# Retuned prologue: LayerNorm pipeline buffering and unrolling on ScalarE, rescaling schedule in the Sturm recurrence, GpSimd ordering, and the eigenbasis tail on TensorE and VectorE

A Trainium2 kernel in raw Bass, reviewed for correctness before it was run.

## The reference

~~~python
import numpy as np
import jax
import jax.numpy as jnp
def _softmax(x, axis=-1):
    return jax.nn.softmax(x, axis=axis)
def _gelu(x):
    return jax.nn.gelu(x, approximate=True)
def _silu(x):
    return jax.nn.silu(x)
def _sigmoid(x):
    return jax.nn.sigmoid(x)
def _layernorm(x, axis=-1, eps=1e-5):
    m = jnp.mean(x, axis=axis, keepdims=True)
    v = jnp.var(x, axis=axis, keepdims=True)
    return (x - m) / jnp.sqrt(v + eps)
def _scatter_add(tgt, idx, src, axis=0):
    return tgt.at[idx].add(src)
def _segment_sum(src, seg, n):
    return jax.ops.segment_sum(src, seg, n)
kernel_name = 'mk_adj_preln_d1_adj_1024_3eb9f1'
def setup_inputs(seed: int = 0):
    np.random.seed(seed)
    _w = jnp.asarray
    def _rec_inputs():
        import jax
        import jax.numpy as jnp
        _gk = jax.random.key(seed)
        x = -7.135e-05 + 1 * jax.random.normal(jax.random.fold_in(_gk, 1), (128, 120, 1024), jnp.float32)
        _w = (1.0 + jnp.arange(120, dtype=jnp.float32)) ** -0.5
        _w = _w / _w.mean()
        _pij = jnp.clip(0.0666667 * _w[:, None] * _w[None, :], 0.0, 1.0)
        _a = jax.random.uniform(jax.random.fold_in(_gk, 2), (120, 120)) < _pij
        _a = jnp.logical_or(_a, jnp.swapaxes(_a, -1, -2))
        _af = _a.astype(jnp.float32)
        _d = jnp.maximum(_af.sum(-1), 1.0) ** -0.5
        _af = _af * _d[..., :, None] * _d[..., None, :]
        adj = _af
        return x, adj
    x, adj = _rec_inputs()
    def _L0_gnn_setup():
        import jax, jax.numpy as jnp
        import numpy as np
        B, N, D_IN, HID, D_OUT = (64, 120, 1024, 128, 1024)
        BN_EPS = 1e-05
        def _pw_conv(x, w, b):
            return jnp.einsum('bcl,oc->bol', x, w) + b[None, :, None]
        def _maxpool2(x):
            Bx, C, L = x.shape
            return x.reshape(Bx, C, L // 2, 2).max(axis=-1)
        key = jax.random.key(seed)
        ks = jax.random.split(key, 12)
        feats = jax.random.normal(ks[0], (B, N, D_IN), jnp.float32)
        R = jax.random.uniform(ks[1], (N, N), jnp.float32)
        A = 0.5 * (R + R.T) * (1.0 - jnp.eye(N, dtype=jnp.float32))
        s = lambda fan: 1.0 / np.sqrt(fan)
        return {'features': feats, 'A': A, 'W1': jax.random.normal(ks[2], (D_IN, HID), jnp.float32) * s(D_IN), 'b1': jnp.zeros((HID,), jnp.float32), 'W2': jax.random.normal(ks[3], (HID, D_OUT), jnp.float32) * s(HID), 'b2': jnp.zeros((D_OUT,), jnp.float32), 'g_w': jax.random.normal(ks[4], (HID, N), jnp.float32) * s(N), 'g_b': jnp.zeros((HID,), jnp.float32), 'th_w': jax.random.normal(ks[5], (HID, N), jnp.float32) * s(N), 'th_b': jnp.zeros((HID,), jnp.float32), 'ph_w': jax.random.normal(ks[6], (HID, N), jnp.float32) * s(N), 'ph_b': jnp.zeros((HID,), jnp.float32), 'wo_w': jax.random.normal(ks[7], (N, HID), jnp.float32) * s(HID), 'wo_b': jnp.zeros((N,), jnp.float32), 'bn_gamma': jax.random.normal(ks[8], (N,), jnp.float32), 'bn_beta': jnp.zeros((N,), jnp.float32), 'bn_mean': jnp.zeros((N,), jnp.float32), 'bn_var': jnp.ones((N,), jnp.float32)}
    _L0_gnn_all = _L0_gnn_setup()
    _L0_gnn_in = {k: v for k, v in _L0_gnn_all.items() if k in ('W1', 'b1', 'W2', 'b2', 'g_w', 'g_b', 'th_w', 'th_b', 'ph_w', 'ph_b', 'wo_w', 'wo_b', 'bn_gamma', 'bn_beta', 'bn_mean', 'bn_var', )}
    del _L0_gnn_all
    return {
        "x": x,
        "adj": adj,
        "L0_gnn_W1": _L0_gnn_in["W1"],
        "L0_gnn_b1": _L0_gnn_in["b1"],
        "L0_gnn_W2": _L0_gnn_in["W2"],
        "L0_gnn_b2": _L0_gnn_in["b2"],
        "L0_gnn_g_w": _L0_gnn_in["g_w"],
        "L0_gnn_g_b": _L0_gnn_in["g_b"],
        "L0_gnn_th_w": _L0_gnn_in["th_w"],
        "L0_gnn_th_b": _L0_gnn_in["th_b"],
        "L0_gnn_ph_w": _L0_gnn_in["ph_w"],
        "L0_gnn_ph_b": _L0_gnn_in["ph_b"],
        "L0_gnn_wo_w": _L0_gnn_in["wo_w"],
        "L0_gnn_wo_b": _L0_gnn_in["wo_b"],
        "L0_gnn_bn_gamma": _L0_gnn_in["bn_gamma"],
        "L0_gnn_bn_beta": _L0_gnn_in["bn_beta"],
        "L0_gnn_bn_mean": _L0_gnn_in["bn_mean"],
        "L0_gnn_bn_var": _L0_gnn_in["bn_var"],
    }
def reference(x, adj, L0_gnn_W1, L0_gnn_b1, L0_gnn_W2, L0_gnn_b2, L0_gnn_g_w, L0_gnn_g_b, L0_gnn_th_w, L0_gnn_th_b, L0_gnn_ph_w, L0_gnn_ph_b, L0_gnn_wo_w, L0_gnn_wo_b, L0_gnn_bn_gamma, L0_gnn_bn_beta, L0_gnn_bn_mean, L0_gnn_bn_var):
    import jax
    import jax.numpy as jnp
    def _L0_gnn_ref(features, A, W1, b1, W2, b2, g_w, g_b, th_w, th_b, ph_w, ph_b, wo_w, wo_b, bn_gamma, bn_beta, bn_mean, bn_var):
        import jax, jax.numpy as jnp
        import numpy as np
        B, N, D_IN, HID, D_OUT = (64, 120, 1024, 128, 1024)
        BN_EPS = 1e-05
        def _pw_conv(x, w, b):
            return jnp.einsum('bcl,oc->bol', x, w) + b[None, :, None]
        def _maxpool2(x):
            Bx, C, L = x.shape
            return x.reshape(Bx, C, L // 2, 2).max(axis=-1)
        degv = A.sum(axis=0) + A.sum(axis=1) - jnp.diagonal(A)
        dinv = jax.lax.stop_gradient(degv ** (-0.5))
        Lap = jnp.diag(degv) - A
        Ln = dinv[:, None] * Lap * dinv[None, :]
        _, U = jnp.linalg.eigh(Ln)
        agg = jnp.einsum('vn,bvd->bnd', U, features)
        h = jax.nn.relu(agg @ W1 + b1)
        out = h @ W2 + b2
        x = out
        g_x = _maxpool2(_pw_conv(x, g_w, g_b)).transpose(0, 2, 1)
        theta_x = _pw_conv(x, th_w, th_b).transpose(0, 2, 1)
        phi_x = _maxpool2(_pw_conv(x, ph_w, ph_b))
        f = jnp.einsum('blc,bcm->blm', theta_x, phi_x)
        f_div_C = jax.nn.softmax(f, axis=-1)
        y = jnp.einsum('blm,bmc->blc', f_div_C, g_x).transpose(0, 2, 1)
        w_y = _pw_conv(y, wo_w, wo_b)
        inv_std = (bn_var + BN_EPS) ** (-0.5)
        w_y = (w_y - bn_mean[None, :, None]) * (inv_std * bn_gamma)[None, :, None] + bn_beta[None, :, None]
        z = w_y + x
        return jnp.einsum('nv,bvd->bnd', U, z) + z
    h = jnp.maximum(_layernorm(x, axis=-1), 0.0)
    x = x + _L0_gnn_ref(h, adj, L0_gnn_W1, L0_gnn_b1, L0_gnn_W2, L0_gnn_b2, L0_gnn_g_w, L0_gnn_g_b, L0_gnn_th_w, L0_gnn_th_b, L0_gnn_ph_w, L0_gnn_ph_b, L0_gnn_wo_w, L0_gnn_wo_b, L0_gnn_bn_gamma, L0_gnn_bn_beta, L0_gnn_bn_mean, L0_gnn_bn_var)
    return x
_drawn_inputs = setup_inputs
def setup_inputs(seed=0):
    import zlib
    import numpy as np
    out = dict(_drawn_inputs(seed))
    spreads = {'L0_gnn_b1': (0.0, 0.1),
     'L0_gnn_b2': (0.0, 0.1),
     'L0_gnn_g_b': (0.0, 0.1),
     'L0_gnn_th_b': (0.0, 0.1),
     'L0_gnn_ph_b': (0.0, 0.1),
     'L0_gnn_wo_b': (0.0, 0.1),
     'L0_gnn_bn_beta': (0.0, 0.1),
     'L0_gnn_bn_mean': (0.0, 0.1),
     'L0_gnn_bn_var': (1.0, 0.2)}
    factors = {}
    for name, (base, spread) in spreads.items():
        noise = np.random.default_rng([zlib.crc32(name.encode()), seed]).standard_normal(out[name].shape)
        drawn = base * np.exp(spread * noise) if base else spread * noise
        out[name] = jnp.asarray(drawn.astype(out[name].dtype))
    for name, factor in factors.items():
        out[name] = (out[name] * factor).astype(out[name].dtype)
    return out
~~~

## The kernel before

This version passed the check below.

Parts that the change does not touch are left out, as marked.

~~~python
from contextlib import ExitStack
import concourse.bass as bass
from concourse import mybir
F32 = mybir.dt.float32
F32R = mybir.dt.float32r
BF16 = mybir.dt.bfloat16
ALU = mybir.AluOpType
ACT = mybir.ActivationFunctionType
AX = mybir.AxisListType
B, N, D, H = 128, 120, 1024, 128
M = D // 2
LN_EPS = 1e-5
BN_EPS = 1e-5
TINY = 1e-30
KC = D // 128
STEPS = N - 2
K = 24
SWEEPS = 2
SEG = 10
NSEG = N // SEG
HALF = N // 2
CUT = 15
NA = N + 2
NM = N + 3
NO = N + 1
OPS = 2 * H + NO
CH = D // 128
EIG_TOL = 8.0 * 2.0 ** -24
def build(nc, x, adj, W1, b1, W2, b2, g_w, g_b, th_w, th_b, ph_w, ph_b, wo_w, wo_b,
          bn_gamma, bn_beta, bn_mean, bn_var, out):
    ctx = ExitStack()
    with ctx:
        def sb(name, shape, dt=F32, where=ctx):
            return where.enter_context(nc.sbuf_tensor(name, shape, dt))
        def pb(name, shape, where=ctx):
            return where.enter_context(nc.psum_tensor(name, shape, F32))
        def sem(name):
            return ctx.enter_context(nc.semaphore(name))
# ... lines 39 to 58 left out
        r_dram = nc.dram_tensor("r_dram", (2, D), F32)
        early = ExitStack()
        with early:
            def eb(name, shape, dt=F32):
                return sb(name, shape, dt, early)
            xin = eb("xin", [N, 2, D])
            frelu = eb("frelu", [N, 2, D])
            junkx = eb("junkx", [N, D], BF16)
            fT = eb("fT", [128, 2, KC * N])
            W1s = eb("W1s", [128, KC, H])
            lns = eb("lns", [N, 2, 1])
            QA = eb("QA", [N, 2 * N])
            strict = eb("strict", [N, N])
            sub = eb("sub", [N, N])
            ones = eb("ones", [N, N])
            XI = eb("XI", [N, N + 32])
# ... lines 75 to 85 left out
            LA = eb("LA", [N, 2 * N])
            DE = eb("DE", [N, 2 * N])
            EB = eb("EB", [N, N + 1])
            AE = eb("AE", [N, N + 1])
            E2 = eb("E2", [N, N + 1])
            DP = eb("DP", [N, N, 2])
            E2P = eb("E2P", [N, N + 1, 2])
            RAD = eb("RAD", [N, 2, N])
# ... lines 94 to 96 left out
            X = eb("X", [N, K])
            SA = eb("SA", [N, HALF + 1, 2, K])
            SP = eb("SP", [N, HALF + 1, 2, K])
            ST = eb("ST", [N, 2, K])
            SM = eb("SM", [N, 2, 2, K])
            SW = eb("SW", [N, 2, 2])
            SR = eb("SR", [N, 2, K])
            kg = eb("kg", [N, K])
            jrow = eb("jrow", [N, N])
            MJ = eb("MJ", [N, N])
            CNT = eb("CNT", [N, K])
            CMP = eb("CMP", [N, K])
            AV = eb("AV", [N, N + 1, 2])
            QV = eb("QV", [N, N + 1, 2])
            RF = eb("RF", [N, N, 2])
            G = eb("G", [N, N])
            OH = eb("OH", [N, N])
            CM = eb("CM", [N, N + 1])
            FO = eb("FO", [N, N])
            FOr = eb("FOr", [N, N])
            LF = eb("LF", [N, N])
            LB = eb("LB", [N, N])
            ZF = eb("ZF", [N, N])
            ZB = eb("ZB", [N, N])
            Z = eb("Z", [N, N])
            SQZ = eb("SQZ", [N, N])
            CT = eb("CT", [N, 4, 7])
            BK = eb("BK", [N, 16])
            VT = MJ
            PB = SP[:, 0:12, :, :].rearrange("p s e k -> p (s e k)").rearrange("p (i g e b) -> p i g e b", i=SEG + 2, g=NSEG, b=2)
            PW = SA[:, 0:11, :, :].rearrange("p s e k -> p (s e k)").rearrange("p (i g e b) -> p i g e b", i=SEG + 1, g=NSEG, b=2)
            MG = SA[:, 12:14, :, :].rearrange("p s e k -> p (s e k)").rearrange("p (r g e b) -> p r g e b", r=2, g=NSEG, b=2)
            PC = SA[:, 14, :, :].rearrange("p e k -> p (e k)").rearrange("p (g e b) -> p g e b", g=NSEG, b=2)
            PX = SA[:, 15, 0, 0:8].rearrange("p (e r b) -> p e r b", e=2, r=2)
            PM = SA[:, 15, 1, 0:24]
            PS = SA[:, 16:22, :, :].rearrange("p s e k -> p (s e k)")[:, 0:264].rearrange("p (i g e) -> p i g e", i=SEG + 1, g=NSEG)
            PD = SA[:, 22:27, :, :].rearrange("p s e k -> p (s e k)").rearrange("p (i g e) -> p i g e", i=SEG, g=NSEG)
# ... lines 134 to 136 left out
            IA = eb("IA", [N, NA])
# ... lines 138 to 261 left out
        SLOTS = B + 5
# ... lines 263 to 331 left out
        def _(pool):
# ... lines 333 to 349 left out
            pool.affine_select(out=sub[:, :], in_=sub[:, :], compare_op=ALU.not_equal, fill=1.0,
                               base=-1, pattern=[[-1, N]], channel_multiplier=1).then_inc(consts, 1)
            pool.wait_ge(dve_out, 1)
            pool.tensor_tensor(colA[:, 6:7], colA[:, 5:6], colA[:, 10:11], ALU.pow).then_inc(pool_out, 1)
            for t, v in ((srow, 0.0), (EB, 0.0), (CM, 0.0), (Uaug, 1.0), (Cop, 0.0), (IA, 0.0), (X, 0.0)):
# ... lines 355 to 357 left out
            def fill(k):
                if k == 1:
# ... lines 360 to 362 left out
                    pool.wait_ge(b2_split, 1)
                    pool.tensor_tensor(b2lo[:, :], b2f[:, :], b2hi[:, :].bitcast(F32), ALU.subtract).then_inc(b2_split, 1)
                if k == 2:
                    chain(pool.iota(kk[:, :], pattern=[[1, K]], base=1, channel_multiplier=0, allow_small_or_imprecise_dtypes=True))
# ... lines 367 to 389 left out
            def masked(level):
# ... lines 391 to 393 left out
                else:
                    pool.wait_ge(wy_ps, WY_P(level - 1))
                chain(pool.memset(wyL, 0.0))
                view = lambda t: t.rearrange("p (b c) -> p b c", c=2 * size)[:, :, size:2 * size]
                chain(pool.affine_select(out=view(wyL), in_=view(wyG), compare_op=ALU.is_ge, fill=0.0, base=0,
                                         pattern=[[-2 * size, blocks], [0, size]], channel_multiplier=1))
                pool.affine_select(out=view(wyL), in_=view(wyL), compare_op=ALU.is_ge, fill=0.0, base=size - 1,
                                   pattern=[[2 * size, blocks], [0, size]], channel_multiplier=-1).then_inc(wy_mask, 1)
            for level in range(7):
                masked(level)
            def rstds(a, z):
                pool.wait_ge(sq_done, z)
                chain(pool.tensor_scalar(rstd[0:N, a:z], rstd[0:N, a:z], 1.0 / D, LN_EPS, ALU.mult, ALU.add))
                pool.tensor_tensor(rstd[0:N, a:z], rstd[0:N, a:z], colA[:, 10:11].to_broadcast([N, z - a]),
                                   ALU.pow).then_inc(rstd_done, 1)
            rstds(0, B // 2)
            pool.wait_ge(dve_out, 5)
            pool.tensor_tensor(pv[:, 6:7], pv[:, 5:6], colA[:, 10:11], ALU.pow).then_inc(pool_out, 1)
            pool.wait_ge(dve_out, 6)
            pool.tensor_tensor(colA[:, 8:9], colA[:, 7:8], colA[:, 10:11], ALU.pow).then_inc(pool_out, 1)
            pool.wait_ge(wy_ps, WY_P(7) + 1)
            pool.memset(xt[0:1, :, :], 0.0).then_inc(xt_free, 1)
            rstds(B // 2, B)
            pool.wait_ge(rstd_done, 2)
            pool.wait_ge(setup_done, 1)
            def fetch(b, par):
                late(pool, h_ps, b - 1)
                pool.tensor_tensor(pst[0:NO, par, :], P1[0:NO, bass.ds(b * H, H)],
                                   rstd[0:NO, bass.ds(b, 1)].to_broadcast([NO, H]), ALU.mult).then_inc(pst_sb, 1)
            def spill(b, c):
                pool.wait_ge(phi_sb, b * CH + c + 1)
                pool.tensor_tensor(p_lo[:, c % 4, :], p[:, c % 4, :], p_hi[:, c % 4, :].bitcast(F32),
                                   ALU.subtract).then_inc(plo_sb, 1)
            def finish(b, par, j):
                f = slice(j * 512, (j + 1) * 512)
# ... lines 429 to 437 left out
                    if c >= POOL_FINISH and runs(b - 1):
                        finish(b - 1, 1 - par, c - POOL_FINISH)
            periods(pool, turn)
        @block.scalar
        def _(act):
            def b_sum(s, par):
                act.wait_ge(x_in[par], s * 8 + 16 - 8 * par)
                act.activation(junkx[:, :], xin[:, par, :], ACT.Copy, scale=-1.0 / D,
                               accum_out=lns[:, par, 0:1]).then_inc(mean_done, 1)
            def b_relu(s, par):
                act.wait_ge(mean_done, s + 1)
                late(act, tr_done, s - 1)
                act.activation(frelu[:, par, :], xin[:, par, :], ACT.Relu, bias=lns[:, par, 0:1]).then_inc(relu_done, 1)
            def b_sq(s, par):
                act.wait_ge(mean_done, s + 1)
                act.activation(junkx[:, :], xin[:, par, :], ACT.Square, bias=lns[:, par, 0:1],
                               accum_out=rstd[0:N, bass.ds(s, 1)]).then_inc(sq_done, 1)
            def b_ft(s, par):
                act.wait_ge(tr_done, s + 1)
                late(act, w1_done, s - 1)
                for j in range(2):
                    last = act.activation(fT[:, par, j * 4 * N:(j + 1) * 4 * N], ps_T[par][:, j, 0:4 * N], ACT.Copy)
                last.then_inc(ft_done, 1)
            def b_p1(s, par):
                act.wait_ge(w1_done, s + 1)
                act.activation(P1[0:N, bass.ds(s * H, H)], ps_m[par][0:N, 0:H], ACT.Copy).then_inc(p1_done, 1)
            def slot(k, par):
                fixed = isinstance(k, int)
                if not fixed or k < B:
                    b_relu(k, par)
                    b_sq(k, par)
                if not fixed or 0 <= k - 2 < B:
                    b_ft(k - 2, par)
                if not fixed or k + 1 < B:
                    act.wait_ge(sq_done, k + 1)
                    b_sum(k + 1, 1 - par)
                if not fixed or 0 <= k - 4 < B:
                    b_p1(k - 4, par)
            act.wait_ge(consts, 1)
            b_sum(0, 0)
            def keep(*copies):
                for out, in_, scale in copies:
                    act.activation(out, in_, ACT.Copy, scale=scale).then_inc(wy_sb, 1)
            def factor(i):
                if i == 0:
                    return
                if i == 1:
                    act.wait_ge(wy_ps, WY_T)
                    keep((wyC[:, 0:N], ps_V[:, 0:N], 1.0), (scol[:, :], ps_V[:, 384:385], -0.5))
                elif i == 2:
                    act.wait_ge(wy_ps, WY_T + 1)
                    act.wait_ge(wy_sb, 2)
                    keep((wyG, ps_V[:, 0:128], 1.0), (wyS[:, 0:N], wyC[:, 0:N], scol[:, 0:1]))
                elif i < 17:
                    level, late_half = (i - 3) // 2, (i - 3) % 2
                    if not late_half:
                        act.wait_ge(wy_ps, WY_P(level))
                        keep((wyP, ps_V[:, 0:128], scol[:, 0:1]))
                    else:
                        act.wait_ge(wy_ps, WY_P(level) + 1)
                        keep((wyX, ps_V[:, 128:256], 1.0), (wyY, ps_V[:, 256:384], 1.0))
                elif i == 17:
                    act.wait_ge(wy_ps, WY_P(7))
                    keep((wyM[:, 0:N], ps_V[:, 0:N], 1.0))
                else:
                    act.wait_ge(wy_ps, WY_P(7) + 1)
                    keep((QA[:, N:2 * N], ps_V[0:N, 128:128 + N], 1.0))
            for k in range(4):
                slot(k, k % 2)
            rounds(act, 4, WY_SLOT, slot)
            for k in range(WY_SLOT, B + 4):
                slot(k, k % 2)
                if k < WY_SLOT + WY_STEPS:
                    factor(k - WY_SLOT)
            act.wait_ge(setup_done, 1)
            def head(b, par, piece):
                if piece == "h":
                    act.wait_ge(h_ps, b + 1)
                    late(act, o_ps, b * 2)
                    act.activation(hT_hi[:, :], ps_M[BANK["h"]][:, 0:N], ACT.Relu).then_inc(hhi_sb, 1)
                if piece in ("o0", "o1"):
# ... lines 519 to 522 left out
                    late(act, res_ps, b * 2 - 3 + j)
                    act.activation(o_hi[0:N, par, f], ps_M[BANK[piece]][0:N, :], ACT.Copy).then_inc(ohi_sb, 1)
                if piece == "ph":
                    act.wait_ge(phmax_sb, b * 2 + 2)
                    late(act, Q_ps, b)
                    act.activation(ph_hi[:, :], phf[:, :], ACT.Copy).then_inc(phhi_sb, 1)
                if piece == "Q":
                    act.wait_ge(Q_ps, b + 1)
                    late(act, E_ps, b * CH - CH)
                    act.activation(Q_hi[0:NA, par, :], ps_M[BANK["Q"]][0:NA, :], ACT.Copy).then_inc(Qhi_sb, 1)
                if piece == "v":
                    act.wait_ge(v_ps, b + 1)
                    late(act, O_ps, b * CH - CH)
                    act.activation(v_hi[:, par, :, 1:NO], ps_M[BANK["v"]][:, 0:4 * N].rearrange("p (m n) -> p m n", n=N),
                                   ACT.Copy).then_inc(vhi_sb, 1)
                if piece in ("m0", "m1"):
                    j = int(piece[1])
                    act.wait_ge(mt_ps, b * 2 + 1 + j)
                    late(act, mrow_in[j], b * 16)
                    act.activation(mrow[:, j, :], ps_S[MBANK[j]][0:4, 0:128], ACT.Copy).then_inc(mrow_sb, 1)
                if piece in ("O0", "O1"):
                    j = int(piece[1])
                    act.wait_ge(O_ps, b * CH + 4 + 4 * j)
                    late(act, o_out[par], (b - par) * 8)
                    act.activation(y[:, par, j * 512:(j + 1) * 512], ps_O[j][0:NO, :], ACT.Copy).then_inc(O_sb, 1)
            def expo(b, c):
                act.wait_ge(E_ps, b * CH + c + 1)
                late(act, plo_sb, b * CH + c - 3)
                act.activation(p[:, c % 4, :], ps_E[c % 2][:, :], ACT.Exp).then_inc(p_sb, 1)
            def lead(b, c):
                act.wait_ge(p_sb, b * CH + c + 1)
                late(act, O_ps, b * CH + c - 3)
                act.activation(p_hi[:, c % 4, :], p[:, c % 4, :], ACT.Copy).then_inc(phi_sb, 1)
            def turn(b, par):
                for c in range(CH):
# ... lines 558 to 563 left out
        def _(pe):
            mm = nc.tensor.matmul
            pe.wait_ge(consts, 1)
            pe.wait_ge(adj_in, 16)
            mm(ps_up[0:N, 0:1], LA[:, 0:N], ones[:, 0:1], start=True, stop=True).then_inc(pe_out, 1)
            pe.wait_ge(dve_out, 2)
            nc.tensor.transpose(ps_up[0:N, 0:N], LA[:, N:2 * N], ident[0:N, 0:N]).then_inc(pe_out, 1)
            pe.wait_ge(dve_out, 3)
            nc.tensor.transpose(ps_up[0:N, 0:N], LA[:, 0:N], ident[0:N, 0:N]).then_inc(pe_out, 1)
            def transposes(s, quarter):
                par = s % 2
# ... lines 575 to 580 left out
                if quarter == 3:
                    last.then_inc(tr_done, 1)
            def product(s, c):
                par = s % 2
                if c == 0:
                    pe.wait_ge(ft_done, s + 1)
                    late(pe, p1_done, s - 1)
                last = mm(ps_m[par][0:N, 0:H], fT[:, par, c * N:(c + 1) * N], W1s[:, c, :],
                          start=(c == 0), stop=(c == KC - 1))
                if c == KC - 1:
                    last.then_inc(w1_done, 1)
            def norm_piece(i):
                t, j = i // UNITS, i % UNITS
                if j < 4 and t < B:
# ... lines 595 to 597 left out
            def reflect(k, placed, wanted):
                L = N - k
# ... lines 600 to 602 left out
                pe.wait_ge(xcol_ready, k + 1)
                mm(ps_V[0:33, 0:L], XI[:, k + 1:k + 34], QA[:, par * N + k:par * N + N], start=True, stop=True).then_inc(ry_ready, 1)
                behind = max(placed, wanted - LN_BEHIND)
                for i in range(placed, behind):
# ... lines 607 to 609 left out
                mm(ps_up[0:N, 0:L + 1], cu, zs[:, N - 1:N + L], start=True, stop=False)
                mm(ps_up[0:N, 0:L + 1], zs[:, N - k:2 * N - k], cs[:, par, N - 1:N + L], start=False, stop=True).then_inc(up_ready, 1)
                for i in range(behind, wanted):
                    norm_piece(i)
# ... lines 614 to 619 left out
            def factor(i):
                if i == 0:
                    pe.wait_ge(c_kept, STEPS)
                    nc.tensor.transpose(ps_V[:, 0:N], wyCT[0:N, :], ident[0:N, 0:N])
                    pe.wait_ge(a_ready, STEPS + 1)
                    mm(ps_V[:, 384:385], srow[:, :], ones[0:1, 0:1], start=True, stop=True).then_inc(wy_ps, 1)
                elif i == 1:
                    pe.wait_ge(wy_sb, 2)
                    mm(ps_V[:, 0:128], wyCT[0:N, :], wyCT[0:N, :], start=True, stop=True).then_inc(wy_ps, 1)
                elif i < 16:
                    level, late_half = (i - 2) // 2, (i - 2) % 2
                    x = wyX if level else ident[:, :]
                    y = wyY if level else ident[:, :]
                    if not late_half:
                        pe.wait_ge(wy_mask, level + 1)
                        pe.wait_ge(wy_sb, WY_G + 1 + 3 * level)
                        mm(ps_V[:, 0:128], wyL, x, start=True, stop=True).then_inc(wy_ps, 1)
                    else:
                        pe.wait_ge(wy_sb, WY_G + 2 + 3 * level)
                        mm(ps_V[:, 128:256], ident[:, :], x, start=True, stop=False)
                        mm(ps_V[:, 128:256], y, wyP, start=False, stop=True)
                        mm(ps_V[:, 256:384], ident[:, :], y, start=True, stop=False)
                        mm(ps_V[:, 256:384], wyP, y, start=False, stop=True).then_inc(wy_ps, 1)
                elif i == 16:
                    pe.wait_ge(wy_sb, WY_G + 1 + 21)
                    mm(ps_V[:, 0:N], wyY, wyS[:, 0:N], start=True, stop=True).then_inc(wy_ps, 1)
                else:
                    pe.wait_ge(wy_sb, WY_G + 2 + 21)
                    mm(ps_V[0:N, 128:128 + N], ident[0:N, 0:N], ident[0:N, 0:N], start=True, stop=False)
                    mm(ps_V[0:N, 128:128 + N], wyC[:, 0:N], wyM[:, 0:N], start=False, stop=True).then_inc(wy_ps, 1)
            pe.wait_ge(dve_out, 4)
            mm(ps_up[0:N, 0:2 * N], ones[:, :], LA[:, :], start=True, stop=True).then_inc(pe_out, 1)
            def basis(i):
                if i == 0:
                    pe.wait_ge(dve_out, 7)
                    nc.tensor.transpose(ps_up[0:N, 0:N], Z[:, :], ident[0:N, 0:N]).then_inc(pe_out, 1)
                elif i == 1:
                    pe.wait_ge(wy_sb, WY_G + 3 + 21)
                    pe.wait_ge(dve_out, 8)
                    mm(ps_up[0:N, 0:N], QA[:, N:2 * N], VT[:, :], start=True, stop=True)
                    mm(ps_up[0:N, N:2 * N], VT[:, :], QA[:, N:2 * N], start=True, stop=True).then_inc(pe_out, 1)
                else:
                    pe.wait_ge(dve_out, 9)
                    mm(ps_up[:, 0:N], wos[:, :], Cop[0:N, 2 * H + 1:OPS], start=True, stop=True)
                    mm(ps_up[0:NA, 2 * N:3 * N], IA[:, :], Cop[0:N, 2 * H + 1:OPS], start=True, stop=True).then_inc(pe_out, 1)
            for i in range(done, (B + 2) * UNITS):
                if i % UNITS == 0 and 0 <= i // UNITS - WY_SLOT - 1 < WY_STEPS - 1:
                    factor(i // UNITS - WY_SLOT - 1)
                if i == GRID_AT * UNITS:
                    pe.wait_ge(wn_ready, 1)
                    for j in range(1, 3):
                        nc.tensor.transpose(ps_up[0:NA, H + j * H:2 * H + j * H], wn[:, j, :], ident[:, :])
                    pe.wait_ge(grid_below, 1)
                    mm(ps_up[0:N, 0:1], MJ[:, :], ones[:, 0:1], start=True, stop=True).then_inc(grid_count, 1)
                norm_piece(i)
                if (i + 1) % UNITS == 0 and (i + 1) // UNITS - TAIL_AT in range(3):
                    basis((i + 1) // UNITS - TAIL_AT)
            pe.wait_ge(setup_done, 1)
            def three(dst, whi, wlo, mhi, mlo, start, stop):
                mm(dst, whi, mhi, start=start, stop=False)
                mm(dst, wlo, mhi, start=False, stop=False)
                return mm(dst, whi, mlo, start=False, stop=stop)
            def head(b, par, piece):
# ... lines 683 to 685 left out
                if piece == "h":
# ... lines 687 to 689 left out
                    late(pe, xr_sb, b * 2 - 2)
                    mm(ps_M[BANK["h"]][:, 0:N], pst[0:NO, par, :], Uaug[0:NO, :], start=True, stop=True).then_inc(h_ps, 1)
                if piece in ("o0", "o1"):
                    j = int(piece[1])
# ... lines 694 to 696 left out
                    if j == 0:
                        late(pe, Qlo_sb, b)
                    three(ps_M[BANK[piece]][0:N, :], hT_hi[:, :], hT_lo[:, :], W2hi[:, f], W2lo[:, f], True, True).then_inc(o_ps, 1)
                if piece in ("ph0", "ph1"):
                    j = int(piece[2])
# ... lines 702 to 714 left out
                if piece in ("res0", "res1"):
# ... lines 716 to 720 left out
                    else:
                        late(pe, gmax_sb, upto(b * 2 + 4, 2 * B))
                        if isinstance(b, int):
                            late(pe, xr_sb, b * 2 + 1)
                    halves(ps_M[BANK[piece]][0:NO, :], 2 * H, OPS, j).then_inc(res_ps, 1)
                if piece == "Q":
                    pe.wait_ge(phhi_sb, b + 1)
# ... lines 728 to 730 left out
                if piece == "v":
# ... lines 732 to 734 left out
                    for m in range(4):
                        last = mm(ps_M[BANK["v"]][:, m * N:(m + 1) * N], gf[:, m * 128:(m + 1) * 128], WcT[:, :],
                                  start=True, stop=True)
                    last.then_inc(v_ps, 1)
                if piece[0] == "c":
                    c = int(piece[1])
# ... lines 741 to 791 left out
        def _(dve):
# ... lines 793 to 807 left out
            T = dve.tensor_tensor
            TS = dve.tensor_scalar
            STT = dve.scalar_tensor_tensor
# ... lines 811 to 853 left out
            def reflect(k):
                L = N - k
# ... lines 856 to 894 left out
                dve.wait_ge(a_ready, k + 1)
                T(QA[:, then + k:then + N], QA[:, now + k:now + N], ps_up[0:N, 1:L + 1], ALU.add).then_inc(a_ready, 1)
                if k + 1 < STEPS:
                    sign()
                dve.tensor_copy(wyCT[0:N, k:k + 1], ps_up[0:N, 0:1]).then_inc(c_kept, 1)
            for k in range(STEPS):
                reflect(k)
            dve.wait_ge(a_ready, STEPS + 1)
            need(did(dve.tensor_copy(QA[:, 0:STEPS:2], QA[:, N:N + STEPS:2])))
            dve.wait_ge(filled, 1)
            mark(T(LA[:, 0:N], QA[:, 0:N], ident[0:N, 0:N], ALU.mult))
            T(LA[:, N:2 * N], QA[:, 0:N], sub[:, :], ALU.mult).then_inc(dve_out, 1)
            dve.wait_ge(params, 16 * PARAMS)
            dve.wait_ge(pe_out, 4)
            mark(dve.tensor_copy(EB[:, 1:N + 1], ps_up[0:N, N:2 * N]))
            step(dve.tensor_copy(DE[:, 0:N], ps_up[0:N, 0:N]))
            dve.tensor_reduce(wn[:, :, N:NO], wn[:, :, 0:N], AX.X, ALU.add).then_inc(wn_ready, 1)
            d_ = DE[:, 0:N]
            step(STT(out=AE[:, :], in0=EB[:, :], scalar=-1.0, in1=EB[:, :], op0=ALU.mult, op1=ALU.max))
            mark(T(E2[:, :], EB[:, :], EB[:, :], ALU.mult))
            step(T(RAD[:, 0, :], AE[:, 0:N], AE[:, 1:N + 1], ALU.add))
            mark(TS(E2[:, :], E2[:, :], TINY, None, ALU.max))
            mark(T(RAD[:, 1, :], d_, RAD[:, 0, :], ALU.add))
            step(T(DE[:, N:2 * N], d_, RAD[:, 0, :], ALU.subtract))
            LO, WID, HST, CN, LAM, SS, RN, MN, THR = 0, 1, 2, 3, 4, 5, 6, 7, 8
# ... lines 920 to 928 left out
            step(dve.tensor_copy(E2P[:, 0:N, 1], E2[:, N:0:-1]))
            def last():
                return base[0] + n[0]
            def did(ins):
                mark(ins)
                return base[0] + n[0]
            def need(i):
                dve.wait_ge(dve_step, i)
            def minors():
                e2 = lambda s: E2P[:, s, :].unsqueeze(2).to_broadcast([N, 2, K])
                def shifted(a):
                    return did(T(SA[:, a:a + 2, :, :].rearrange("p s e k -> p (s e) k"),
                                 DP[:, a:a + 2, :].rearrange("p s e -> p (s e)").unsqueeze(2).to_broadcast([N, 4, K]),
                                 X[:, :].unsqueeze(1).to_broadcast([N, 4, K]), ALU.subtract))
                sized = 0
                def weighed(s):
                    q = s - 13
                    if q >= 0 and q % 8 < 2 and q < 48:
                        need(sized)
                        w = SW[:, q % 8, :].unsqueeze(2).to_broadcast([N, 2, K])
                    else:
                        w = e2(s)
                    mark(T(SM[:, s % 2, :, :], w, SP[:, s - 1, :, :], ALU.mult))
# ... lines 952 to 956 left out
                need(rows)
                for s in range(1, HALF):
                    need(made)
                    turned = did(T(ST[:, :, :], SA[:, s, :, :], SP[:, s, :, :], ALU.mult))
                    if s + 1 < HALF:
                        weighed(s + 1)
                    phase = (s - 8) % 8 if 8 <= s < 54 else 8
                    if s % 2 and s + 2 < HALF:
                        rows = shifted(s + 2)
                    if phase == 0:
                        sized = did(dve.tensor_reduce(size, SP[:, s - 1:s + 1, :, :].rearrange("p s e k -> p e s k"), AX.XY,
                                                      ALU.max, apply_absolute_value=True))
                    elif phase == 1:
                        need(sized)
                        sized = did(TS(size, size, TINY, None, ALU.max))
                    elif phase == 2:
                        need(sized)
                        sized = did(dve.reciprocal(size, size))
                    elif phase == 3:
                        need(sized)
                        sized = did(T(SW[:, :, :], E2P[:, s + 2:s + 4, :], size.unsqueeze(1).to_broadcast([N, 2, 2]), ALU.mult))
                    elif phase == 4:
                        need(rows)
                        need(sized)
                        rows = did(T(SA[:, s + 1, :, :], SA[:, s + 1, :, :], size.unsqueeze(2).to_broadcast([N, 2, K]), ALU.mult))
                    need(turned)
                    made = did(T(SP[:, s + 1, :, :], ST[:, :, :], SM[:, s % 2, :, :], ALU.subtract))
                    if s % 2 == 0:
                        need(rows)
                need(made)
            def count():
                f, fb, r, rb = SP[:, HALF, 0, :], SP[:, HALF - 1, 0, :], SP[:, HALF, 1, :], SP[:, HALF - 1, 1, :]
                mark(T(ST[:, 0, :], f, r, ALU.mult))
                mark(STT(out=ST[:, 1, :], in0=fb, scalar=E2P[:, HALF, 0:1], in1=rb, op0=ALU.mult, op1=ALU.mult))
                step(TS(SR[:, 0, :], f, 0.0, -2.0, ALU.is_lt, ALU.mult))
# ... lines 992 to 1006 left out
            step(T(below, CNT[:, :].unsqueeze(1).to_broadcast([N, N, K]),
                   jrow[:, :].unsqueeze(2).to_broadcast([N, N, K]), ALU.is_le))
            dve.tensor_reduce(MJ[:, :], below, AX.X, ALU.add).then_inc(grid_below, 1)
            dve.wait_ge(grid_count, 1)
            mark(dve.tensor_copy(Cop[:, 0:2 * H], ps_up[0:NA, 2 * H:4 * H]))
# ... lines 1012 to 1095 left out
            step(T(Z[:, :], Z[:, :], FO[:, :], ALU.subtract))
            dve.tensor_tensor_reduce(SQZ[:, :], Z[:, :], Z[:, :], 1.0, 0.0, ALU.mult, ALU.add, c_(pv, SS)).then_inc(dve_out, 1)
            TS(c_(colA, 7), c_(colA, 4), BN_EPS, None, ALU.add).then_inc(dve_out, 1)
            mark(dve.tensor_reduce(c_(pv, 9), d_, AX.X, ALU.max))
            step(dve.tensor_reduce(c_(pv, 10), d_, AX.X, ALU.min))
# ... lines 1101 to 1138 left out
            step(TS(c_(pv, 14), c_(pv, 14), -1.0, None, ALU.add))
            TS(Z[:, :], Z[:, :], c_(pv, 14), None, ALU.mult).then_inc(dve_out, 1)
            dve.wait_ge(pool_out, 3)
            step(T(c_(colA, 8), c_(colA, 8), c_(colA, 1), ALU.mult))
            mark(TS(wos[:, :], wos[:, :], c_(colA, 8), None, ALU.mult))
            step(T(c_(colA, 9), c_(colA, 0), c_(colA, 3), ALU.subtract))
            mark(STT(out=c_(IA, NO), in0=c_(colA, 9), scalar=c_(colA, 8), in1=c_(colA, 2), op0=ALU.mult, op1=ALU.add))
            dve.wait_ge(pe_out, 5)
            dve.tensor_copy(VT[:, :], ps_up[0:N, 0:N]).then_inc(dve_out, 1)
            dve.wait_ge(pe_out, 6)
            step(dve.tensor_copy(Uaug[0:N, :], ps_up[0:N, 0:N]))
            T(Cop[0:N, 2 * H + 1:OPS], ps_up[0:N, N:2 * N], ident[0:N, 0:N], ALU.add).then_inc(dve_out, 1)
            def split(hi, lo, full):
                step(dve.tensor_copy(hi, full))
                mark(T(lo, full, hi.bitcast(F32), ALU.subtract))
            split(W2hi[:, :], W2lo[:, :], W2f[:, :])
            split(Qwhi[:, :], Qwlo[:, :], wn[:, 0, :])
            dve.wait_ge(dve_out, 9)
            dve.wait_ge(pe_out, 7)
            step(T(Cop[96:NA, 2 * H + 1:OPS], Cop[96:NA, 2 * H + 1:OPS], ps_up[96:NA, 2 * N:3 * N], ALU.add))
            split(Chi[:, :], Clo[:, :], Cop[:, :])
            mark(dve.tensor_copy(WcT[:, :], ps_up[:, 0:N]))
            dve.wait_ge(dve_step, base[0] + n[0])
            dve.wait_ge(p1_done, B)
            dve.wait_ge(b1_in, 16)
            dve.memset(phf[:, 0:1], 0.0).then_inc(setup_done, 1)
            dve.wait_ge(setup_done, 1)
            def head(b, par, piece):
                if piece == "h":
                    dve.wait_ge(hhi_sb, b + 1)
                    late(dve, o_ps, b * 2)
                    STT(out=hT_lo[:, :], in0=ps_M[BANK["h"]][:, 0:N], scalar=0.0, in1=hT_hi[:, :].bitcast(F32),
                        op0=ALU.max, op1=ALU.subtract).then_inc(hlo_sb, 1)
                if piece in ("o0", "o1"):
                    j = int(piece[1])
                    f = slice(j * 512, (j + 1) * 512)
                    dve.wait_ge(ohi_sb, b * 2 + 1 + j)
                    T(o_lo[0:N, par, f], ps_M[BANK[piece]][0:N, :], o_hi[0:N, par, f].bitcast(F32), ALU.subtract).then_inc(olo_sb, 1)
                if piece in ("pm0", "pm1"):
                    j = int(piece[2])
                    dve.wait_ge(ph_ps, b * 2 + 1 + j)
                    late(dve, phlo_sb, b)
                    dve.tensor_reduce(phf[:, j * 256:(j + 1) * 256], ps_M[BANK["ph" + piece[2]]][:, :].rearrange("p (m t) -> p m t", t=2),
                                      AX.X, ALU.max).then_inc(phmax_sb, 1)
                if piece == "ph":
                    dve.wait_ge(phhi_sb, b + 1)
                    T(ph_lo[:, :], phf[:, :], ph_hi[:, :].bitcast(F32), ALU.subtract).then_inc(phlo_sb, 1)
                if piece in ("gm0", "gm1"):
                    j = int(piece[2])
                    dve.wait_ge(g_ps, b * 2 + 1 + j)
                    late(dve, v_ps, b)
                    dve.tensor_reduce(gf[:, j * 256:(j + 1) * 256], ps_M[BANK["g" + piece[2]]][:, :].rearrange("p (m t) -> p m t", t=2),
                                      AX.X, ALU.max).then_inc(gmax_sb, 1)
                if piece == "Q":
                    dve.wait_ge(Qhi_sb, b + 1)
                    T(Q_lo[0:NA, par, :], ps_M[BANK["Q"]][0:NA, :], Q_hi[0:NA, par, :].bitcast(F32), ALU.subtract).then_inc(Qlo_sb, 1)
                if piece == "v":
                    dve.wait_ge(vhi_sb, b + 1)
                    T(v_lo[:, par, :, 1:NO], ps_M[BANK["v"]][:, 0:4 * N].rearrange("p (m n) -> p m n", n=N),
                      v_hi[:, par, :, 1:NO].bitcast(F32), ALU.subtract).then_inc(vlo_sb, 1)
                if piece in ("xr0", "xr1"):
                    j = int(piece[2])
# ... lines 1201 to 1203 left out
                    late(dve, y_sb, b * 2 - 2)
                    T(acc[:, par, f], ps_M[BANK["res" + piece[2]]][0:NO, :], xt[0:NO, par, f], ALU.add).then_inc(xr_sb, 1)
                if piece[0] == "c":
                    c = int(piece[1])
                    dve.wait_ge(S_ps, b * CH + c + 1)
                    late(dve, mt_ps, b * 2)
                    dve.tensor_reduce(nmx[:, c:c + 1], ps_S[SBANK[c]][:, :], AX.X, ALU.max, negate=True).then_inc(max_sb, 1)
                if piece == "inv":
                    dve.wait_ge(den_in, b * 16 + 16)
# ... lines 1213 to 1219 left out
                for c in range(CH):
                    pieces(head, DVE_SLOTS[c], b, par)
            periods(dve, turn)
PARAMS = 15
XN, S2, ROOT, GATE, GATE2, SGN, REC, PAIR, AC, TWICE = range(10)
UNITS = 12
TAIL_AT = B
LN_RATE, LN_LEAD, LN_BEHIND = (9, 1), 2, 3
GRID_AT = 99
WY_SLOT, WY_STEPS = 94, 19
WY_T, WY_G = 1, 3
WY_P = lambda level: 3 + 2 * level
LAG = 2
PE_SLOTS = [[("v", 0), ("ph0", 1), ("m1", 0)], [("ph1", 1), ("res0", 0)], [("g0", 1)], [("g1", 1), ("Q", 1)],
            [("c0", 1), ("c1", 1), ("res1", 0)], [("c2", 1), ("c3", 1), ("h", 2)],
            [("c4", 1), ("m0", 1), ("o0", 2), ("c5", 1)], [("c6", 1), ("c7", 1), ("o1", 2)]]
ACT_SLOTS = [[("v", 0), ("m1", 0)], [("ph", 1)], [("O1", -1)], [("Q", 1)], [], [("h", 2)],
             [("m0", 1), ("o0", 2), ("O0", 0)], [("o1", 2)]]
DVE_SLOTS = [[("v", 0), ("pm0", 1)], [("pm1", 1), ("xr0", 0), ("ph", 1)], [("gm0", 1)], [("gm1", 1), ("inv", -1), ("Q", 1)],
             [("c0", 1), ("c1", 1), ("xr1", 0)], [("c2", 1), ("c3", 1), ("h", 2), ("norm", -1)],
             [("c4", 1), ("c5", 1), ("o0", 2)], [("c6", 1), ("c7", 1), ("o1", 2)]]
POOL_FETCH, POOL_FINISH = 4, 6
BANK = {"v": 0, "ph0": 1, "ph1": 0, "res0": 1, "g0": 0, "g1": 1, "Q": 0, "res1": 1, "h": 1, "o0": 0, "o1": 1}
SBANK = [0, 1, 0, 1, 1, 0, 1, 0]
MBANK = [0, 1]
_INS = ['x', 'adj'] + ['L0_gnn_' + s for s in (
    'W1', 'b1', 'W2', 'b2', 'g_w', 'g_b', 'th_w', 'th_b', 'ph_w', 'ph_b', 'wo_w', 'wo_b',
    'bn_gamma', 'bn_beta', 'bn_mean', 'bn_var')]
def kernel(**inputs):
# ... lines 1249 to 1254 left out
    for name in _INS:
        a = _np.ascontiguousarray(inputs[name])
        arrays[f"in_{name}_dram"] = a
        args.append(nc.dram_tensor(f"in_{name}_dram", a.shape, _mybir.dt.from_np(a.dtype), kind="ExternalInput").ap())
    out = nc.dram_tensor("out_dram", (B, N, D), _mybir.dt.float32, kind="ExternalOutput").ap()
# ... lines 1260 to 1263 left out
~~~

## The change

The change shortens the critical path before the main batch loop. ScalarE's LayerNorm slots become fully static, `fT` gets a third buffer, and the junk output of the sum and square passes moves into the part of `P1` that is filled last. In `minors` the next row is made earlier in each trip, with the rescaling moved one row later. GpSimd computes `rstd` in four pieces, and the basis products run after the last LayerNorm piece, with VectorE reordered so that `Cop` and the W2 split are ready sooner.

~~~diff
--- before.py
+++ after.py
@@ -62,10 +62,10 @@
             def eb(name, shape, dt=F32):
                 return sb(name, shape, dt, early)
             xin = eb("xin", [N, 2, D])
             frelu = eb("frelu", [N, 2, D])
-            junkx = eb("junkx", [N, D], BF16)
-            fT = eb("fT", [128, 2, KC * N])
+            junkx = P1[0:N, (B - 4) * H:B * H].bitcast(BF16)
+            fT = eb("fT", [128, 3, KC * N])
             W1s = eb("W1s", [128, KC, H])
             lns = eb("lns", [N, 2, 1])
             QA = eb("QA", [N, 2 * N])
             strict = eb("strict", [N, N])
@@ -406,16 +406,18 @@
                 chain(pool.tensor_scalar(rstd[0:N, a:z], rstd[0:N, a:z], 1.0 / D, LN_EPS, ALU.mult, ALU.add))
                 pool.tensor_tensor(rstd[0:N, a:z], rstd[0:N, a:z], colA[:, 10:11].to_broadcast([N, z - a]),
                                    ALU.pow).then_inc(rstd_done, 1)
             rstds(0, B // 2)
+            rstds(B // 2, B * 3 // 4)
+            rstds(B * 3 // 4, B * 7 // 8)
+            pool.wait_ge(wy_ps, WY_P(7) + 1)
+            pool.memset(xt[0:1, :, :], 0.0).then_inc(xt_free, 1)
             pool.wait_ge(dve_out, 5)
             pool.tensor_tensor(pv[:, 6:7], pv[:, 5:6], colA[:, 10:11], ALU.pow).then_inc(pool_out, 1)
             pool.wait_ge(dve_out, 6)
             pool.tensor_tensor(colA[:, 8:9], colA[:, 7:8], colA[:, 10:11], ALU.pow).then_inc(pool_out, 1)
-            pool.wait_ge(wy_ps, WY_P(7) + 1)
-            pool.memset(xt[0:1, :, :], 0.0).then_inc(xt_free, 1)
-            rstds(B // 2, B)
-            pool.wait_ge(rstd_done, 2)
+            rstds(B * 7 // 8, B)
+            pool.wait_ge(rstd_done, 4)
             pool.wait_ge(setup_done, 1)
             def fetch(b, par):
                 late(pool, h_ps, b - 1)
                 pool.tensor_tensor(pst[0:NO, par, :], P1[0:NO, bass.ds(b * H, H)],
@@ -440,39 +442,44 @@
             periods(pool, turn)
         @block.scalar
         def _(act):
             def b_sum(s, par):
-                act.wait_ge(x_in[par], s * 8 + 16 - 8 * par)
-                act.activation(junkx[:, :], xin[:, par, :], ACT.Copy, scale=-1.0 / D,
+                act.wait_ge(x_in[par], (s // 2 + 1) * 16)
+                act.activation(junkx, xin[:, par, :], ACT.Copy, scale=-1.0 / D,
                                accum_out=lns[:, par, 0:1]).then_inc(mean_done, 1)
             def b_relu(s, par):
                 act.wait_ge(mean_done, s + 1)
                 late(act, tr_done, s - 1)
                 act.activation(frelu[:, par, :], xin[:, par, :], ACT.Relu, bias=lns[:, par, 0:1]).then_inc(relu_done, 1)
             def b_sq(s, par):
                 act.wait_ge(mean_done, s + 1)
-                act.activation(junkx[:, :], xin[:, par, :], ACT.Square, bias=lns[:, par, 0:1],
-                               accum_out=rstd[0:N, bass.ds(s, 1)]).then_inc(sq_done, 1)
+                act.activation(junkx, xin[:, par, :], ACT.Square, bias=lns[:, par, 0:1],
+                               accum_out=rstd[0:N, s:s + 1]).then_inc(sq_done, 1)
             def b_ft(s, par):
                 act.wait_ge(tr_done, s + 1)
-                late(act, w1_done, s - 1)
+                late(act, w1_done, s - 2)
                 for j in range(2):
-                    last = act.activation(fT[:, par, j * 4 * N:(j + 1) * 4 * N], ps_T[par][:, j, 0:4 * N], ACT.Copy)
+                    last = act.activation(fT[:, s % 3, j * 4 * N:(j + 1) * 4 * N], ps_T[par][:, j, 0:4 * N], ACT.Copy)
                 last.then_inc(ft_done, 1)
             def b_p1(s, par):
                 act.wait_ge(w1_done, s + 1)
-                act.activation(P1[0:N, bass.ds(s * H, H)], ps_m[par][0:N, 0:H], ACT.Copy).then_inc(p1_done, 1)
-            def slot(k, par):
-                fixed = isinstance(k, int)
-                if not fixed or k < B:
+                if s == B - 4:
+                    act.wait_ge(sq_done, B)
+                act.activation(P1[0:N, s * H:(s + 1) * H], ps_m[par][0:N, 0:H], ACT.Copy).then_inc(p1_done, 1)
+            def slot(k):
+                par = k % 2
+                if k < B:
                     b_relu(k, par)
+                if k < B - 1:
                     b_sq(k, par)
-                if not fixed or 0 <= k - 2 < B:
+                if 0 <= k - 2 < B:
                     b_ft(k - 2, par)
-                if not fixed or k + 1 < B:
+                if k == B - 1:
+                    b_sq(k, par)
+                if k + 1 < B:
                     act.wait_ge(sq_done, k + 1)
                     b_sum(k + 1, 1 - par)
-                if not fixed or 0 <= k - 4 < B:
+                if 0 <= k - 4 < B:
                     b_p1(k - 4, par)
             act.wait_ge(consts, 1)
             b_sum(0, 0)
             def keep(*copies):
@@ -501,14 +508,11 @@
                     keep((wyM[:, 0:N], ps_V[:, 0:N], 1.0))
                 else:
                     act.wait_ge(wy_ps, WY_P(7) + 1)
                     keep((QA[:, N:2 * N], ps_V[0:N, 128:128 + N], 1.0))
-            for k in range(4):
-                slot(k, k % 2)
-            rounds(act, 4, WY_SLOT, slot)
-            for k in range(WY_SLOT, B + 4):
-                slot(k, k % 2)
-                if k < WY_SLOT + WY_STEPS:
+            for k in range(B + 4):
+                slot(k)
+                if WY_SLOT <= k < WY_SLOT + WY_STEPS:
                     factor(k - WY_SLOT)
             act.wait_ge(setup_done, 1)
             def head(b, par, piece):
                 if piece == "h":
@@ -584,9 +588,9 @@
                 par = s % 2
                 if c == 0:
                     pe.wait_ge(ft_done, s + 1)
                     late(pe, p1_done, s - 1)
-                last = mm(ps_m[par][0:N, 0:H], fT[:, par, c * N:(c + 1) * N], W1s[:, c, :],
+                last = mm(ps_m[par][0:N, 0:H], fT[:, s % 3, c * N:(c + 1) * N], W1s[:, c, :],
                           start=(c == 0), stop=(c == KC - 1))
                 if c == KC - 1:
                     last.then_inc(w1_done, 1)
             def norm_piece(i):
@@ -665,16 +669,18 @@
             for i in range(done, (B + 2) * UNITS):
                 if i % UNITS == 0 and 0 <= i // UNITS - WY_SLOT - 1 < WY_STEPS - 1:
                     factor(i // UNITS - WY_SLOT - 1)
                 if i == GRID_AT * UNITS:
-                    pe.wait_ge(wn_ready, 1)
+                    pe.wait_ge(wn_ready, 3)
                     for j in range(1, 3):
                         nc.tensor.transpose(ps_up[0:NA, H + j * H:2 * H + j * H], wn[:, j, :], ident[:, :])
                     pe.wait_ge(grid_below, 1)
                     mm(ps_up[0:N, 0:1], MJ[:, :], ones[:, 0:1], start=True, stop=True).then_inc(grid_count, 1)
                 norm_piece(i)
-                if (i + 1) % UNITS == 0 and (i + 1) // UNITS - TAIL_AT in range(3):
-                    basis((i + 1) // UNITS - TAIL_AT)
+                if i == TAIL_AT * UNITS - 1:
+                    basis(0)
+            basis(1)
+            basis(2)
             pe.wait_ge(setup_done, 1)
             def three(dst, whi, wlo, mhi, mlo, start, stop):
                 mm(dst, whi, mhi, start=start, stop=False)
                 mm(dst, wlo, mhi, start=False, stop=False)
@@ -904,12 +910,13 @@
             dve.wait_ge(filled, 1)
             mark(T(LA[:, 0:N], QA[:, 0:N], ident[0:N, 0:N], ALU.mult))
             T(LA[:, N:2 * N], QA[:, 0:N], sub[:, :], ALU.mult).then_inc(dve_out, 1)
             dve.wait_ge(params, 16 * PARAMS)
+            dve.tensor_reduce(wn[:, :, N:NO], wn[:, :, 0:N], AX.X, ALU.add).then_inc(wn_ready, 1)
             dve.wait_ge(pe_out, 4)
-            mark(dve.tensor_copy(EB[:, 1:N + 1], ps_up[0:N, N:2 * N]))
-            step(dve.tensor_copy(DE[:, 0:N], ps_up[0:N, 0:N]))
-            dve.tensor_reduce(wn[:, :, N:NO], wn[:, :, 0:N], AX.X, ALU.add).then_inc(wn_ready, 1)
+            dve.tensor_copy(EB[:, 1:N + 1], ps_up[0:N, N:2 * N]).then_inc(wn_ready, 1)
+            dve.tensor_copy(DE[:, 0:N], ps_up[0:N, 0:N]).then_inc(wn_ready, 1)
+            dve.wait_ge(wn_ready, 3)
             d_ = DE[:, 0:N]
             step(STT(out=AE[:, :], in0=EB[:, :], scalar=-1.0, in1=EB[:, :], op0=ALU.mult, op1=ALU.max))
             mark(T(E2[:, :], EB[:, :], EB[:, :], ALU.mult))
             step(T(RAD[:, 0, :], AE[:, 0:N], AE[:, 1:N + 1], ALU.add))
@@ -941,9 +948,9 @@
                                  DP[:, a:a + 2, :].rearrange("p s e -> p (s e)").unsqueeze(2).to_broadcast([N, 4, K]),
                                  X[:, :].unsqueeze(1).to_broadcast([N, 4, K]), ALU.subtract))
                 sized = 0
                 def weighed(s):
-                    q = s - 13
+                    q = s - 14
                     if q >= 0 and q % 8 < 2 and q < 48:
                         need(sized)
                         w = SW[:, q % 8, :].unsqueeze(2).to_broadcast([N, 2, K])
                     else:
@@ -959,11 +966,15 @@
                     need(made)
                     turned = did(T(ST[:, :, :], SA[:, s, :, :], SP[:, s, :, :], ALU.mult))
                     if s + 1 < HALF:
                         weighed(s + 1)
+                    need(turned)
+                    made = did(T(SP[:, s + 1, :, :], ST[:, :, :], SM[:, s % 2, :, :], ALU.subtract))
+                    if s % 2 == 0:
+                        need(rows)
+                    elif s + 2 < HALF:
+                        rows = shifted(s + 2)
                     phase = (s - 8) % 8 if 8 <= s < 54 else 8
-                    if s % 2 and s + 2 < HALF:
-                        rows = shifted(s + 2)
                     if phase == 0:
                         sized = did(dve.tensor_reduce(size, SP[:, s - 1:s + 1, :, :].rearrange("p s e k -> p e s k"), AX.XY,
                                                       ALU.max, apply_absolute_value=True))
                     elif phase == 1:
@@ -973,17 +984,14 @@
                         need(sized)
                         sized = did(dve.reciprocal(size, size))
                     elif phase == 3:
                         need(sized)
-                        sized = did(T(SW[:, :, :], E2P[:, s + 2:s + 4, :], size.unsqueeze(1).to_broadcast([N, 2, 2]), ALU.mult))
+                        sized = did(T(SW[:, :, :], E2P[:, s + 3:s + 5, :], size.unsqueeze(1).to_broadcast([N, 2, 2]), ALU.mult))
                     elif phase == 4:
-                        need(rows)
                         need(sized)
-                        rows = did(T(SA[:, s + 1, :, :], SA[:, s + 1, :, :], size.unsqueeze(2).to_broadcast([N, 2, K]), ALU.mult))
-                    need(turned)
-                    made = did(T(SP[:, s + 1, :, :], ST[:, :, :], SM[:, s % 2, :, :], ALU.subtract))
-                    if s % 2 == 0:
-                        need(rows)
+                        scaled = did(T(SA[:, s + 2, :, :], SA[:, s + 2, :, :], size.unsqueeze(2).to_broadcast([N, 2, K]), ALU.mult))
+                    elif phase == 5 and s > 8:
+                        need(scaled)
                 need(made)
             def count():
                 f, fb, r, rb = SP[:, HALF, 0, :], SP[:, HALF - 1, 0, :], SP[:, HALF, 1, :], SP[:, HALF - 1, 1, :]
                 mark(T(ST[:, 0, :], f, r, ALU.mult))
@@ -1144,15 +1152,17 @@
             step(T(c_(colA, 9), c_(colA, 0), c_(colA, 3), ALU.subtract))
             mark(STT(out=c_(IA, NO), in0=c_(colA, 9), scalar=c_(colA, 8), in1=c_(colA, 2), op0=ALU.mult, op1=ALU.add))
             dve.wait_ge(pe_out, 5)
             dve.tensor_copy(VT[:, :], ps_up[0:N, 0:N]).then_inc(dve_out, 1)
-            dve.wait_ge(pe_out, 6)
-            step(dve.tensor_copy(Uaug[0:N, :], ps_up[0:N, 0:N]))
-            T(Cop[0:N, 2 * H + 1:OPS], ps_up[0:N, N:2 * N], ident[0:N, 0:N], ALU.add).then_inc(dve_out, 1)
             def split(hi, lo, full):
                 step(dve.tensor_copy(hi, full))
                 mark(T(lo, full, hi.bitcast(F32), ALU.subtract))
-            split(W2hi[:, :], W2lo[:, :], W2f[:, :])
+            i_hi = did(dve.tensor_copy(W2hi[:, :], W2f[:, :]))
+            dve.wait_ge(pe_out, 6)
+            T(Cop[0:N, 2 * H + 1:OPS], ps_up[0:N, N:2 * N], ident[0:N, 0:N], ALU.add).then_inc(dve_out, 1)
+            mark(dve.tensor_copy(Uaug[0:N, :], ps_up[0:N, 0:N]))
+            need(i_hi)
+            mark(T(W2lo[:, :], W2f[:, :], W2hi[:, :].bitcast(F32), ALU.subtract))
             split(Qwhi[:, :], Qwlo[:, :], wn[:, 0, :])
             dve.wait_ge(dve_out, 9)
             dve.wait_ge(pe_out, 7)
             step(T(Cop[96:NA, 2 * H + 1:OPS], Cop[96:NA, 2 * H + 1:OPS], ps_up[96:NA, 2 * N:3 * N], ALU.add))
@@ -1222,9 +1232,9 @@
             periods(dve, turn)
 PARAMS = 15
 XN, S2, ROOT, GATE, GATE2, SGN, REC, PAIR, AC, TWICE = range(10)
 UNITS = 12
-TAIL_AT = B
+TAIL_AT = B + 2
 LN_RATE, LN_LEAD, LN_BEHIND = (9, 1), 2, 3
 GRID_AT = 99
 WY_SLOT, WY_STEPS = 94, 19
 WY_T, WY_G = 1, 3
~~~

## The check

The check is the build for the chip, then a run in the instruction-level simulator with its race detector on. The run must end, and the outputs must be finite and agree with the reference within bounds. The ways it can end:

A. it passes
B. a data race: two accesses to the same memory (SBUF, PSUM or DRAM) that nothing orders, a PSUM bank conflict among them
C. a semaphore race: a wait that different increments can meet, or an increment or clear that is not ordered with a wait and can change what the wait sees
D. deadlock or hang: instructions wait on each other for ever, whether the build finds the cycle, the simulator stops, or the run times out
E. NaN or inf turns up in an output or on the way
F. wrong values: finite, but they differ from the reference by more than the check allows
G. a read of memory that was never written or still holds another tile's data, or an access out of bounds
H. the build refuses the kernel: no space, an operand or instruction that the hardware rules do not allow, or a check of the builder such as low-precision accumulation
I. the chip stops the program with an error

## The review, before the run

**Basis tail, ps_up (least trusted).** `dve_out` reaches 5 at `SQZ`, 6 at `c_(colA, 7)`, 7 at the scaled `Z`, 8 at the `VT` copy and 9 at the `Cop` add. `pe_out` 6 is `basis(1)`, which leaves two products in `ps_up[0:N, 0:N]` and `ps_up[0:N, N:2 * N]`. VectorE reads both.

The old order was `step(dve.tensor_copy(Uaug[0:N, :], ps_up[0:N, 0:N]))`, then the `Cop` add with `.then_inc(dve_out, 1)`. The ninth increment therefore meant that both reads were over.

The new order issues the `Cop` add with its increment first, then `mark(dve.tensor_copy(Uaug[0:N, :], ps_up[0:N, 0:N]))`. That copy signals only `dve_step`.

`basis(2)` is unchanged. It does `pe.wait_ge(dve_out, 9)` and then `mm(ps_up[:, 0:N], wos[:, :], Cop[0:N, 2 * H + 1:OPS], start=True, stop=True)`. This overwrites the columns that the `Uaug` copy reads, 0 to 119 on partitions 0 to 119. TensorE has no later wait before this product, so the VectorE read and the TensorE write are unordered.

The second product, into `ps_up[0:NA, 2 * N:3 * N]`, goes to the same bank while the copy may be reading. The Trainium skill's PSUM page says such a meeting in one bank and quadrant is a collision error, not a stall. VectorE's own later waits on `dve_out` 9 and `pe_out` 7 do not protect the copy, because TensorE needs only the ninth increment.

**`minors`.** Rescaling moves one row: for `s=11`, `SW` takes `E2P[14:16]`. At `s=12`, `SA[14]` is scaled after `need(rows)` for `shifted(13)`. `weighed(14)` and `weighed(15)` use `q = 0, 1`. So `SP[15]` is scaled, and the `SP[14]` term in `SP[16]` gets the factor through `SW[1]`.

The last group computes at `s=48..52` and applies at rows 54 and 55, inside `q < 48`. `need(scaled)` at phase 5 (`s=13`, …, 53) precedes the read of `SA[s+1]`. `ST` and the two `SM` halves are reused only after `need(made)`. Safe.

**`junkx` inside `P1`.** Four batches of 128 fp32 are 1024 bf16, the right width. `b_p1(B-4)` waits `sq_done >= B`. `b_sq(B-1)` is issued in slot 127 and that `b_p1` in slot 128, so there is no self-deadlock. Consecutive junk writes stay chained through `mean_done` and `sq_done`. Safe, given that the size-changing bitcast builds.

**`fT` with three buffers.** Writing slot `s % 3` needs product `s-3` finished, which is `w1_done >= s-2`, as written. Both engines index by `s % 3`. `ps_m` and `ps_T` keep parity. Net cost is 3840 − 2048 = 1792 bytes per partition; the allocation total is not visible.

**`x_in` waits.** `(s // 2 + 1) * 16` equals the old expression for both parities.

**`wn_ready`.** Three VectorE increments: the reduce, `EB`, `DE`. TensorE waits for 3 before its transposes into `ps_up`, so the earlier reads of that bank are protected. VectorE waits for 3 before using `EB` and `DE`.

**GpSimd.** The `rstds` ranges 0–64, 64–96, 96–112 and 112–128 cover all columns once, and the final wait of 4 matches. The wait for `sq_done` 112 and `wy_ps` 18 before the `dve_out` 5 work closes no cycle: ScalarE and TensorE pass slots 111 and 112 without needing `pool_out` 2 or 3, and the slot-99 grid wait needs only earlier VectorE work. The `xt` memset keeps its `wy_ps` guard.

**W2 split.** `need(i_hi)` precedes the subtraction. Safe.

A 3%, B 88%, C 1%, D 2%, E 0.5%, F 1.5%, G 1%, H 2.5%, I 0.5%.

Forecast: B

## The result

The version failed with a data race.

~~~text
PsumBankConflict: PSUM bank conflict (core 0): PE WRITE(ps_up) and the earlier DVE READ(ps_up) both use PSUM bank 1, partitions 0-31, and nothing orders them: the earlier instruction is DVE instruction #3417 and engine PE is only synchronized with DVE instructions through #3416. Two engines may not access one 2048-byte PSUM bank within the same 32-partition quadrant at the same time, reads included and whether or not their bytes overlap (here partitions 0-119 on DVE and 0-127 on PE): the bank is one single-ported RAM per partition and the hardware does not arbitrate. On trn2 the NEFF runs to completion and NRT reports TRAINIUM_NC_ERROR_TYPE_PSUM_COLLISION (NRT_EXEC_COMPLETED_WITH_ERR, code 1004), a colliding read can return corrupted data and a colliding Activation or DVE write is mostly dropped; measured for every pairing of a PE write, an Activation read or write and a DVE read or write in one block, clean across quadrants and across banks. Order the two with a semaphore wait, or put them on different banks. (neuron-cc's scheduler fences such pairs, in a pass concourse does not run; Tile serializes the accesses to each PSUM bank.)
Prior Instruction I-14455 : DVE TensorCopy out=[dt.float32@Uaug_set:[[120, 120], [1, 120]]] in=[dt.float32@ps_up_set:[[512, 120], [1, 120]]]  update:S[dve_step]++1
Current Instruction I-6991 :  PE Matmult wait:S[dve_out]>=9 out=[dt.float32@ps_up_set:[[512, 128], [1, 120]]] in=[dt.float32@Cop_set+257:[[377, 120], [1, 120]], dt.float32@wos_set:[[128, 120], [1, 128]]] start_tensor_calc=True stop_tensor_calc=True tile_size=(128, 128) tile_position=(0, 0) 
~~~

## The repair

A later version passed the same check. Against the failing version:

~~~diff
--- before.py
+++ after.py
@@ -1152,20 +1152,20 @@
             step(T(c_(colA, 9), c_(colA, 0), c_(colA, 3), ALU.subtract))
             mark(STT(out=c_(IA, NO), in0=c_(colA, 9), scalar=c_(colA, 8), in1=c_(colA, 2), op0=ALU.mult, op1=ALU.add))
             dve.wait_ge(pe_out, 5)
             dve.tensor_copy(VT[:, :], ps_up[0:N, 0:N]).then_inc(dve_out, 1)
             def split(hi, lo, full):
                 step(dve.tensor_copy(hi, full))
                 mark(T(lo, full, hi.bitcast(F32), ALU.subtract))
             i_hi = did(dve.tensor_copy(W2hi[:, :], W2f[:, :]))
             dve.wait_ge(pe_out, 6)
+            mark(dve.tensor_copy(Uaug[0:N, :], ps_up[0:N, 0:N]))
             T(Cop[0:N, 2 * H + 1:OPS], ps_up[0:N, N:2 * N], ident[0:N, 0:N], ALU.add).then_inc(dve_out, 1)
-            mark(dve.tensor_copy(Uaug[0:N, :], ps_up[0:N, 0:N]))
             need(i_hi)
             mark(T(W2lo[:, :], W2f[:, :], W2hi[:, :].bitcast(F32), ALU.subtract))
             split(Qwhi[:, :], Qwlo[:, :], wn[:, 0, :])
             dve.wait_ge(dve_out, 9)
             dve.wait_ge(pe_out, 7)
             step(T(Cop[96:NA, 2 * H + 1:OPS], Cop[96:NA, 2 * H + 1:OPS], ps_up[96:NA, 2 * N:3 * N], ALU.add))
             split(Chi[:, :], Clo[:, :], Cop[:, :])
             mark(dve.tensor_copy(WcT[:, :], ps_up[:, 0:N]))
             dve.wait_ge(dve_step, base[0] + n[0])
~~~

## Why

**The lines.** The changed VectorE tail issues these in order, after `dve.wait_ge(pe_out, 6)`:

- `T(Cop[0:N, 2 * H + 1:OPS], ps_up[0:N, N:2 * N], ident[0:N, 0:N], ALU.add).then_inc(dve_out, 1)`
- `mark(dve.tensor_copy(Uaug[0:N, :], ps_up[0:N, 0:N]))`

Both read the pair of products that `basis(1)` left in `ps_up`. Only the first signals `dve_out`. Counting `dve_out`: `SQZ` makes 5, `c_(colA, 7)` makes 6, the scaled `Z` makes 7, the `VT` copy makes 8 and the `Cop` add makes 9. The copy increments only `dve_step`, as the tool's prior instruction shows (`update:S[dve_step]++1`).

On TensorE, `basis(2)` does `pe.wait_ge(dve_out, 9)` and then `mm(ps_up[:, 0:N], wos[:, :], Cop[0:N, 2 * H + 1:OPS], start=True, stop=True)`. The ninth increment shows that the add is over. It says nothing of the copy issued after it, and TensorE waits on nothing else between `basis(1)` and this product.

**How the message comes about.** The tool names the copy as VectorE instruction #3417 and says that PE is synchronized with VectorE only through #3416. #3416 is not printed by name. It fits the `Cop` add, which stands directly before the copy and carries the ninth increment.

The PE instruction reads `Cop_set+257`, and 2 * 128 + 1 is 257. It also carries `wait:S[dve_out]>=9`, so it is the first product of `basis(2)`. It writes columns 0 to 119 on 128 partitions, while the copy reads columns 0 to 119 on 120 partitions. The two therefore share a bank and quadrants, and also the same bytes. Besides the bank collision, the copy could pick up the `wos` product instead of the basis.

In the passing version before the change, `step(dve.tensor_copy(Uaug[0:N, :], ps_up[0:N, 0:N]))` stood before the add. The ninth increment then came after both reads.

**The repair.** It moves one line: the `Uaug` copy now stands before the `Cop` add. Both reads of `ps_up` precede the ninth increment again, so the existing wait of `basis(2)` covers them. No wait, bank or count is changed.

This orders the accesses and is not a way around the check. VectorE's queue is strict FIFO, and the signal rides on the later of the two readers. The copy keeps `mark`, so nothing new is awaited between the copy and the add. The run that passed shows that the checker takes the add's completion as covering the earlier copy.

**What had no part in it.** The failing and the repaired versions differ in that line alone. The third `fT` buffer, `junkx` inside `P1`, the shifted rescaling in `minors`, the four `rstds` pieces, the `wn_ready` counts and the W2 split are therefore all in the version that passed. Moving `basis(1)` and `basis(2)` behind the loop, with the new `TAIL_AT`, also stays.

**Not settled.** The check reports missing order. How often the copy and the product would overlap in time, and whether `Uaug` would have come out wrong in a given run, is not shown.

## On a chip

Yes, it could do harm: the Trainium skill's page "PSUM — Partial Sum Buffer" says that a TensorE write meeting a VectorE read in one bank and quadrant is not arbitrated, ends with status 1004 and mostly gives the reader wrong data. By the code, the product also overwrites the very columns being copied, so `Uaug` could hold part of the wrong matrix even without a same-cycle meeting. How likely the overlap is on a chip was not run.

## The review in hindsight

The review was right in letter, place and mechanism. The deciding step was to count `dve_out` up to 9, find that the ninth increment now rides on the `Cop` add, and then ask which read of `ps_up` comes after it: "That copy signals only `dve_step`." It then followed the semaphore to its consumer, `basis(2)`, and compared the columns written, 0 to 119, with those still being read.

It also saw that VectorE's own later waits on `dve_out` and `pe_out` hold VectorE and not TensorE. The other areas it called safe are all unchanged in the version that passed.

## What to carry to other kernels

When two instructions on one engine read a PSUM tile and only one of them signals the semaphore that the tile's next writer waits on, let that signal ride on the last reader, or have the writer wait for something else that covers that read. After any reordering, list which reads come after the increment, then check what the waiting engine writes next. A later wait on the reader's own engine does not by itself protect a buffer from another engine. For PSUM, make the comparison by bank and quadrant and not only by bytes.
